# Decoder layer: causal attention, Fourier delay correlation and Sinkhorn stream mixing

A Trainium2 kernel in Tile, and a series of changes to it. Each change is traced through the code, then its result is given.

The first part projects four groups of four batches with weights and activations split into high and low float32r halves, and stores rotated queries, keys, values and context spectra in the DRAM tiles `qd`, `kd`, `vd` and `sd`. The second part runs one generator `batch(b)` per batch: attention with the row maxima subtracted through two extra contraction rows, the output projection, a correlation that keeps nine delays per channel, and the routing in `logits` and `branch`. When batch 6, 12 or 15 ends, `mixed` runs Sinkhorn for its group and adds the mixed streams to `out` by accumulating DMAs. A heap over the yielded times, with batches `PERIOD` apart, fixes only the order in which the code is traced. Tiles come from pools with few slots per tag, and tracked reads and writes of tiles order the engines and DMAs.

## The inputs

The reference program's inputs, by name, type and shape:

~~~text
x: float32 [16, 128, 1024]
ctx_4096: float32 [16, 128, 1024]
L0_attn_Wq: float32 [1024, 1024]
L0_attn_Wk: float32 [1024, 256]
L0_attn_Wv: float32 [1024, 256]
L0_attn_Wo: float32 [1024, 1024]
L0_ffn_W_res: float32 [16, 1024]
L0_ffn_W_pre: float32 [4, 1024]
L0_ffn_W_post: float32 [4, 1024]
L0_ffn_H_res_base: float32 [4, 4]
L0_ffn_H_pre_base: float32 [4]
L0_ffn_H_post_base: float32 [4]
L0_ffn_gate: float32 [1]
L0_ffn_W_branch: float32 [256, 256]
~~~

## The kernel

This version passes the check below.

~~~python
import heapq
import math
from contextlib import ExitStack
import numpy as np
import concourse.bass as bass
import concourse.tile as tile
from concourse import mybir
from concourse._compat import with_exitstack
FP = mybir.dt.float32
FR = mybir.dt.float32r
BF = mybir.dt.bfloat16
AF = mybir.ActivationFunctionType
ALU = mybir.AluOpType
AX = mybir.AxisListType
PSUM = bass.MemoryType.PSUM
DRAM = bass.MemoryType.DRAM
B, L, D = 16, 128, 1024
NK = D // 128
HD, NH, NKV = 32, 32, 8
TG = 4
W = TG * 128
NQKV = D + 2 * NKV * HD
ENDS = [7, 13, 16]
TOPK = 9
ITERS = 50
REFRESH = 7
TAU = 0.1
LN_EPS = 1e-5
RMS_EPS = 1.1920929e-07
PERIOD = 33
T_S, T_MX, T_M, T_ST, T_PT, T_SUM, T_DIV, T_OUT = 0, 3.29, 13.22, 1.0, 2.56, 54.8, 422239.83, 5.08
T_LN, T_X, T_DEL, T_TOP, T_WT, T_X2, T_DLD = 7.24, 5, 0, 9.35, 3.53, 2.3, 1.0
T_Z, T_ZT, T_LT, T_LOG, T_XP, T_XPT = 15, 2.82, 0.76, 8.03, 14.22, 1.18
SKS, MIXS = [45.0, 257.52, 400.81, 8, 8, 8], [11.22, 56.61, 24.78, 4, 4, 4]
NB = dict(mz=2, mx=1, hm=1, z=1, pt=4, xt=3, sv=2, s=2, P=2, qn=1, kept=2, corr=2, wT=2, ch=2, c=3, R=2)
HEAD = [[], [0], [1], [1, 0]]
SPEC = [[0, 0, 0, 0], [1, 1, 1, 1], [1, 1, 1, 1], [1, 1, 1, 1]]
BATCHES = 16
NF, SQ = 2, 0
XPA, YA = 0, 2
NEWT = 1
ACC, RSA = 1, 0
T_FILL, T_SPEC = 39.7, 24.48
REUSE, LNA = 'tile', 11
SKPS = [3, 0, 0, 0, 0, 0]
BIG = 3.0e38
NEG = -1.0e30
FIRST = ["ident", "cos", "sin", "f_c", "f_u"]
SECOND = ["mask", "f_k", "f_w", "g", "ge", "go", "sel"]
def constant_matrices():
    m = {}
    inv = (1.0 / np.float32(500000.0) ** (np.arange(0, HD, 2, dtype=np.float32) / np.float32(HD))).astype(np.float32)
    freqs = (np.arange(L, dtype=np.float32)[:, None] * inv[None]).astype(np.float32)
    m["cos"] = np.repeat(np.cos(freqs).T, 8, 0)
    m["sin"] = np.repeat(np.sin(freqs).T, 8, 0)
    p = np.arange(128)
    m["mask"] = np.where(p[None] > p[:, None], NEG, 0.0)
    m["ident"] = np.eye(128)
    t, f = np.arange(128)[:, None], np.arange(64)[None]
    sign = (-1.0) ** t
    even = 2 * np.pi * ((t * f) % 128) / 128
    odd = 2 * np.pi * ((t * (2 * f + 1)) % 256) / 256
    im = -np.sin(even)
    im[:, :1] = sign
    m["f_k"] = np.concatenate([np.cos(even), im], 1)
    m["f_c"] = m["f_k"].copy()
    m["f_c"][127, 0] += 128
    m["f_w"] = np.concatenate([np.cos(odd), -np.sin(odd)], 1)
    m["f_u"] = m["f_w"].copy()
    m["f_u"][127] -= m["f_w"].sum(0)
    g = np.concatenate([np.cos(even), -np.sin(even)], 1).T * 2 / 128
    g[0], g[64] = 0, sign[:, 0] / 128
    m["g"] = g
    ge = np.concatenate([np.cos(even), np.sin(even)], 1).T / 128
    ge[0], ge[64] = 1 / 256, sign[:, 0] / 256
    m["ge"] = ge
    m["go"] = np.concatenate([np.cos(odd), np.sin(odd)], 1).T / 128
    m["sel"] = (p[:, None] % 32 == p[None]) * 1.0
    return np.ascontiguousarray(np.stack([m[k] for k in FIRST + SECOND], 1).astype(np.float32))
def constant_tokens():
    return np.repeat(np.eye(32, dtype=np.float32), 4, 0)
@with_exitstack
def tile_decoder(ctx: ExitStack, tc, x, cx, wqkv, wo, wlog, base, gate, wb, mats, toks, zero, eye4, out):
    nc = tc.nc
    ACT, DVE, POOL, PE, SP = nc.scalar, nc.vector, nc.gpsimd, nc.tensor, nc.sync
    ACT.preload_act_table_set("natural_log_exp_and_others")
    MAXQ = ACT
    SPQ = (SP, ACT)[SQ]
    cpool = ctx.enter_context(tc.tile_pool(name="const", bufs=1))
    small = ctx.enter_context(tc.tile_pool(name="small", bufs=3))
    dram = ctx.enter_context(tc.tile_pool(name="dram", bufs=1, space=DRAM))
    ident = cpool.tile([128, 128], FP, name="ident")
    qd = [dram.tile([TG, 2, 4, 2, 128, 128], FP, name=f"qd{g}") for g in range(B // TG)]
    kd = [dram.tile([TG, 2, 2, 128, 128], FP, name=f"kd{g}") for g in range(B // TG)]
    vd = [dram.tile([128, 256], FP, name=f"vd{b}") for b in range(B)]
    sd = dram.tile([B, 2, 2, 128, D], FP, name="sd")
    def rsqrt(v, eps):
        ve = small.tile([128, 1], FP, name="ve")
        DVE.tensor_scalar_add(ve, v, eps)
        r = small.tile([128, 1], FP, name="r")
        ACT.activation(r, ve, AF.Ln)
        r0 = small.tile([128, 1], FP, name="r0")
        ACT.activation(r0, r, AF.Exp, scale=-0.5)
        h = small.tile([128, 1], FP, name="h")
        DVE.scalar_tensor_tensor(h, r0, ve, r0, ALU.mult, ALU.mult)
        DVE.tensor_scalar(h, h, -0.5, 1.5, ALU.mult, ALU.add)
        r1 = small.tile([128, 1], FP, name="r1")
        DVE.tensor_mul(r1, r0, h)
        return r1
    def layernorm(o, i):
        st = small.tile([128, 2, 6], FP, name="st")
        for n in range(2):
            DVE.bn_stats(st[:, n, :], i[:, n * 512 : (n + 1) * 512])
        mv = small.tile([128, 2], FP, name="mv")
        DVE.bn_aggr(mv, st)
        r = rsqrt(mv[:, 1:2], LN_EPS)
        DVE.tensor_scalar(o, i, mv[:, 0:1], r, ALU.subtract, ALU.mult)
        return mv[:, 1:2], r
    def layernorm_act(o, i, sums, norm):
        mean = small.tile([128, 1], FP, name="mean")
        DVE.tensor_scalar(mean, sums[:, 0:1], sums[:, 1:2], -1.0 / D, ALU.add, ALU.mult)
        var = small.tile([128, 1], FP, name="var")
        ACT.activation(o, i, AF.Square, bias=mean, accum_out=var)
        DVE.tensor_scalar_mul(var, var, 1.0 / D)
        r = rsqrt(var, LN_EPS)
        if norm:
            DVE.tensor_mul(mean, mean, r)
            ACT.activation(o, i, AF.Identity, bias=mean, scale=r)
        else:
            DVE.tensor_scalar(o, i, mean, r, ALU.add, ALU.mult)
        return var, r
    def over(a, n):
        return a.unsqueeze(2).to_broadcast([128, a.shape[1], n])
    def repeat(a, n):
        return a.unsqueeze(1).to_broadcast([128, n, a.shape[1]])
    context = ExitStack()
    p2 = context.enter_context(tc.tile_pool(name="att2", bufs=2, side="right"))
    ps_f = ctx.enter_context(tc.tile_pool(name="ps_f", bufs=3, space=PSUM))
    with ExitStack() as att:
        xp = att.enter_context(tc.tile_pool(name="xs", bufs=2))
        wp = att.enter_context(tc.tile_pool(name="w", bufs=1))
        ps_mm = att.enter_context(tc.tile_pool(name="ps_mm", bufs=5, space=PSUM))
        am = p2.tile([128, len(FIRST) - 1, 128], FP, name="am", bufs=1)
        A = {k: am[:, i, :] for i, k in enumerate(FIRST[1:])}
        wh = wp.tile([128, NK, NQKV], FR, name="wh")
        wl = wp.tile([128, NK, NQKV], FR, name="wl")
        nc.scalar.dma_start(out=ident, in_=mats[:, 0, :])
        nc.scalar.dma_start(out=am, in_=mats[:, 1 : len(FIRST), :])
        def weights(j, n):
            k, c = slice(n * 4, n * 4 + 4), slice(j * 256, (j + 1) * 256)
            raw = p2.tile([128, 4, 256], FP, name="raw", padded_shape=[128, 4, 256])
            (SP, nc.scalar)[n].dma_start(out=raw, in_=wqkv[j, n])
            ACT.copy(wh[:, k, c], raw)
            (DVE, POOL)[n].tensor_sub(wl[:, k, c], raw, wh[:, k, c].bitcast(FP))
        def transposed(b, xh, xl):
            xt = p2.tile([128, D], FP, name="xt")
            SP.dma_start(out=xt, in_=x[b])
            layernorm(xt, xt)
            at = slice(b % TG * 128, (b % TG + 1) * 128)
            for h in range(2):
                tp = ps_f.tile([128, 4, 128], FP, name="ps")
                for k in range(4):
                    PE.transpose(tp[:, k, :], xt[:, (4 * h + k) * 128 : (4 * h + k + 1) * 128], ident)
                ACT.copy(xh[h][:, :, at], tp)
                DVE.tensor_sub(xl[h][:, :, at], tp, xh[h][:, :, at].bitcast(FP))
        def spectra(b):
            cb = p2.tile([128, D], FP, name="raw")
            SP.dma_start(out=cb, in_=cx[b])
            for i, m in enumerate(("f_c", "f_u")):
                re, im = sd[b, i, 0], sd[b, i, 1]
                F = p2.tile([128, D], FP, name="F", bufs=NF)
                for n in range(2):
                    cols = slice(n * 512, (n + 1) * 512)
                    ps = ps_f.tile([128, 512], FP, name="ps")
                    PE.matmul(ps, lhsT=A[m], rhs=cb[:, cols], start=True, stop=True)
                    ACT.copy(F[:, cols], ps)
                SPQ.dma_start(out=re[0:64, :], in_=F[0:64, :])
                o = 1 - i
                if o:
                    SPQ.dma_start(out=re[64:65, :], in_=F[64:65, :])
                SPQ.dma_start(out=re[64 + o : 128, :], in_=F[o:64, :])
                for h in range(2):
                    SPQ.dma_start(out=im[64 * h + o : 64 * h + 64, :], in_=F[64 + o : 128, :])
        four = lambda a: a.rearrange("p (t l) -> p t l", t=TG)
        def rotated(xh, xl, col, d):
            xs = []
            for u in range(2):
                ps = ps_mm.tile([128, W], FP, name="mm")
                c = slice(col + u * 128, col + (u + 1) * 128)
                for k in range(NK):
                    h, r = xh[k // 4][:, k % 4, :], xl[k // 4][:, k % 4, :]
                    PE.matmul(ps, lhsT=wh[:, k, c], rhs=h, start=k == 0, stop=False)
                    PE.matmul(ps, lhsT=wh[:, k, c], rhs=r, start=False, stop=False)
                    PE.matmul(ps, lhsT=wl[:, k, c], rhs=h, start=False, stop=k == NK - 1)
                xs.append(ps)
            co, si = repeat(A["cos"], TG), repeat(A["sin"], TG)
            for u in range(2):
                a = p2.tile([128, W], FP, name="ra")
                DVE.tensor_mul(four(a), four(xs[0]), (co, si)[u])
                b = p2.tile([128, W], FP, name="rb")
                DVE.tensor_mul(four(b), four(xs[1]), (si, co)[u])
                POOL.tensor_tensor(a, a, b, (ALU.subtract, ALU.add)[u])
                hi = p2.tile([128, W], FR, name="hi")
                ACT.copy(hi, a)
                lo = p2.tile([128, W], FR, name="lo")
                POOL.tensor_sub(lo, a, hi.bitcast(FP))
                for i, o in enumerate((hi, lo)):
                    SP.dma_start(out=d[:, i, u].rearrange("b c t -> c b t"), in_=four(o.bitcast(FP)))
        def values(g, xh, xl):
            for t in range(TG):
                ps = ps_mm.tile([128, 256], FP, name="mm", padded_shape=[128, W])
                at = slice(t * 128, (t + 1) * 128)
                for k in range(NK):
                    h, r = xh[k // 4][:, k % 4, at], xl[k // 4][:, k % 4, at]
                    vh, vl = wh[:, k, D + 256 :], wl[:, k, D + 256 :]
                    PE.matmul(ps, lhsT=h, rhs=vh, start=k == 0, stop=False)
                    PE.matmul(ps, lhsT=r, rhs=vh, start=False, stop=False)
                    PE.matmul(ps, lhsT=h, rhs=vl, start=False, stop=k == NK - 1)
                v = p2.tile([128, 256], FP, name="v", bufs=1)
                ACT.copy(v, ps)
                SP.dma_start(out=vd[g * TG + t], in_=v)
        def tokens(g):
            xh = [xp.tile([128, 4, W], FR, name=f"xh{h}") for h in range(2)]
            xl = [xp.tile([128, 4, W], FR, name=f"xl{h}") for h in range(2)]
            for t in range(TG):
                transposed(g * TG + t, xh, xl)
                yield xh, xl
        done = [0]
        def more_spectra(n):
            for _ in range(n):
                if done[0] < B:
                    spectra(done[0])
                    done[0] += 1
        blocks = iter([(j, n) for j in (4, 5, 0, 1, 2, 3) for n in range(2)])
        def more_weights(n):
            for _ in range(n):
                if (j := next(blocks, None)) is not None:
                    weights(*j)
        SP.dma_start(out=sd[:, 0, 1, 0:128:64, :], in_=zero)
        for t, ahead in enumerate(tokens(0)):
            for what in HEAD[t]:
                (more_weights if what else more_spectra)(1)
        for g in range(B // TG):
            xh, xl = ahead
            coming = iter(tokens(g + 1) if g + 1 < B // TG else ())
            more_weights(2)
            rotated(xh, xl, D, kd[g])
            more_weights(2)
            values(g, xh, xl)
            for p in range(4):
                more_weights(2)
                rotated(xh, xl, p * 256, qd[g][:, :, p])
                more_spectra(SPEC[g][p])
                ahead = next(coming, None)
    wp = ctx.enter_context(tc.tile_pool(name="wo", bufs=1, reuse_waits=REUSE))
    q1 = ctx.enter_context(tc.tile_pool(name="seq1", bufs=1, reuse_waits=REUSE))
    q2 = ctx.enter_context(tc.tile_pool(name="seq2", bufs=2, reuse_waits=REUSE))
    q3 = ctx.enter_context(tc.tile_pool(name="seq3", bufs=3, reuse_waits=REUSE))
    late = []
    def q_late():
        if not late:
            more_spectra(B)
            context.close()
            late.append(ctx.enter_context(tc.tile_pool(name="late", bufs=1, side="right", reuse_waits=REUSE)))
        return late[0]
    sk = ctx.enter_context(tc.tile_pool(name="sink", bufs=1, reuse_waits=REUSE))
    ps_sc = ctx.enter_context(tc.tile_pool(name="ps_sc", bufs=2, space=PSUM, reuse_waits=REUSE))
    ps_av = ctx.enter_context(tc.tile_pool(name="ps_av", bufs=1, space=PSUM, reuse_waits=REUSE))
    ps_o = ctx.enter_context(tc.tile_pool(name="ps_o", bufs=1, space=PSUM, reuse_waits=REUSE))
    bm = wp.tile([128, len(SECOND), 128], FP, name="bm")
    M = {k: bm[:, i, :] for i, k in enumerate(SECOND)}
    base_sb = wp.tile([128, 24], FP, name="base_sb")
    gate_sb = wp.tile([128, 1], FP, name="gate_sb")
    toks_sb = wp.tile([128, 32], FP, name="toks_sb")
    eye_sb = wp.tile([128, 16], FP, name="eye_sb")
    wlog_sb = wp.tile([128, NK, 32], FP, name="wlog_sb")
    wb_sb = wp.tile([128, 2, 256], FP, name="wb_sb")
    woh = wp.tile([128, NK, D], FR, name="woh")
    wol = wp.tile([128, NK, D], FR, name="wol")
    identb = wp.tile([128, 128], BF, name="identb")
    maskb = wp.tile([128, 128], BF, name="maskb")
    ones = wp.tile([128, 32], FP, name="ones")
    KS = [wp.tile([98, NKV * 128], FR, name=f"ks{i}") for i in range(2)]
    SP.dma_start(out=bm, in_=mats[:, len(FIRST) :, :])
    nc.scalar.dma_start(out=base_sb, in_=base.partition_broadcast(128))
    nc.scalar.dma_start(out=gate_sb, in_=gate.partition_broadcast(128))
    nc.scalar.dma_start(out=toks_sb, in_=toks)
    nc.scalar.dma_start(out=eye_sb, in_=eye4.partition_broadcast(128))
    nc.scalar.dma_start(out=wlog_sb, in_=wlog.rearrange("(k p) n -> p k n", p=128))
    nc.scalar.dma_start(out=wb_sb, in_=wb.rearrange("(k p) n -> p k n", p=128))
    DVE.tensor_copy(identb, ident)
    DVE.tensor_copy(maskb, M["mask"])
    POOL.memset(ones, 1.0)
    NINTH = [wp.tile([128, 4, 8], FP, name=f"ninth{i}") for i in range(3)]
    for i in range(3):
        POOL.memset(NINTH[i], -BIG)
    turn = [0]
    two = wp.tile([128, 1], FP, name="two")
    POOL.memset(two, 2.0)
    for i in range(2):
        POOL.memset(KS[i][96:98, :].bitcast(FP), 1.0)
    def weights_out(c):
        raw = q2.tile([128, D], FP, name="sv", bufs=NB["sv"], padded_shape=[128, D])
        SP.dma_start(out=raw, in_=wo[c * 128 : (c + 1) * 128, :])
        ACT.copy(woh[:, c, :], raw)
        (DVE, POOL)[c % 2].tensor_sub(wol[:, c, :], raw, woh[:, c, :].bitcast(FP))
    sg = wp.tile([128, 1], FP, name="sg")
    DVE.tensor_scalar(sg, gate_sb, -1.0, 87.0, ALU.mult, ALU.min)
    ACT.activation(sg, sg, AF.Exp)
    DVE.tensor_scalar_add(sg, sg, 1.0)
    sig = wp.tile([128, 1], FP, name="sig")
    DVE.reciprocal(sig, sg)
    rest = wp.tile([128, 1], FP, name="rest")
    DVE.tensor_scalar(rest, sig, -1.0, 1.0, ALU.mult, ALU.add)
    diag = wp.tile([128, 16], FP, name="diag")
    DVE.tensor_scalar_mul(diag, eye_sb, rest)
    scale = 1.0 / math.sqrt(HD)
    def keys(b):
        g, t = divmod(b, TG)
        ks = KS[b % 2]
        rows = kd[g][t].rearrange("i u (d h) t -> i (u d) (h t)", h=8)
        for r, i in enumerate((0, 1, 0)):
            SP.dma_start(out=ks[32 * r : 32 * r + 32, :].bitcast(FP), in_=rows[i])
        return ks
    def queries(b, f):
        g, t = divmod(b, TG)
        qs = q2.tile([98, 2, 1024], FR, name="qs")
        rows = qd[g][t, :, 2 * f : 2 * f + 2].rearrange("i p u (d h) t -> i (u d) p (h t)", h=8)
        for r, i in enumerate((0, 0, 1)):
            SP.dma_start(out=qs[32 * r : 32 * r + 32].bitcast(FP), in_=rows[i])
        return qs.rearrange("r p c -> r (p c)")
    def maxima(b, ks, qs, f):
        mx = small.tile([128, 16], FP, name="mx")
        for s in range(4):
            g = 4 * f + s
            sc = ps_sc.tile([128, 4, 128], FP, name="sc")
            PE.matmul(sc, lhsT=identb, rhs=repeat(maskb, 4), start=True, stop=False)
            for j in range(4):
                h = 4 * s + j
                PE.matmul(
                    sc[:, j, :],
                    lhsT=qs[0:96, h * 128 : (h + 1) * 128],
                    rhs=ks[0:96, g * 128 : (g + 1) * 128],
                    start=False,
                    stop=j == 3,
                )
            DVE.tensor_reduce(mx[:, 4 * s : 4 * s + 4], sc, AX.X, ALU.max)
            yield T_S
        yield T_MX
        tp = ps_sc.tile([16, 128], FP, name="sc", padded_shape=[128, 512])
        PE.transpose(tp, mx, ident)
        nm = q2.tile([16, 2, 128], FR, name="nm")
        ACT.activation(nm[:, 0], tp, AF.Copy, scale=-1.0)
        DVE.scalar_tensor_tensor(nm[:, 1], tp, -1.0, nm[:, 0].bitcast(FP), ALU.mult, ALU.subtract)
        for i in range(2):
            MAXQ.dma_start(
                out=qs[96 + i : 97 + i, :].bitcast(FP).rearrange("i (h t) -> i h t", h=16), in_=nm[:, i].bitcast(FP)
            )
    def attended(b, ks, qs, v, f):
        pts = []
        for s in range(4):
            g = 4 * f + s
            st = ps_sc.tile([128, 512], FP, name="sc")
            PE.matmul(
                st, lhsT=ks[:, g * 128 : (g + 1) * 128], rhs=qs[:, s * 512 : (s + 1) * 512], start=True, stop=True
            )
            pt = q3.tile([128, 4, 128], FP, name="pt", bufs=NB["pt"])
            ACT.activation(pt.rearrange("p j t -> p (j t)"), st, AF.Exp, scale=scale)
            POOL.affine_select(
                pt, pt, pattern=[[0, 4], [1, 128]], compare_op=ALU.is_ge, fill=0.0, base=0, channel_multiplier=-1
            )
            pts.append(pt)
            yield T_ST
        yield T_PT
        sm = ps_av.tile([128, 512], FP, name="sm")
        for s, pt in enumerate(pts):
            PE.matmul(sm[32 * s : 32 * s + 32, :], lhsT=ones, rhs=pt, start=True, stop=True)
        av = ps_av.tile([128, 512], FP, name="av")
        for s, pt in enumerate(pts):
            n = (4 * f + s) * HD
            PE.matmul(av[32 * s : 32 * s + 32, :], lhsT=v[:, n : n + HD], rhs=pt, start=True, stop=True)
        R = q2.tile([128, 512], FP, name="R", bufs=NB["R"])
        ACT.activation(R, sm, AF.Ln)
        ACT.activation(R, R, AF.Exp, scale=-1.0)
        c = q2.tile([128, 512], FP, name="c", bufs=NB["c"])
        if NEWT == 0:
            DVE.tensor_mul(c, R, av)
        elif NEWT == 1:
            DVE.scalar_tensor_tensor(c, R, -1.0, sm, ALU.mult, ALU.mult)
            DVE.scalar_tensor_tensor(R, c, 2.0, R, ALU.add, ALU.mult)
            DVE.tensor_mul(c, R, av)
        elif NEWT == 3:
            e = q2.tile([128, 512], FP, name="e", bufs=1)
            DVE.tensor_mul(e, R, sm)
            DVE.tensor_mul(c, R, av)
            DVE.scalar_tensor_tensor(c, e, -2.0, c, ALU.add, ALU.mult)
        else:
            e = q2.tile([128, 512], FP, name="e", bufs=1)
            DVE.tensor_mul(e, R, sm)
            DVE.tensor_mul(c, R, av)
            if NEWT == 2:
                ACT.activation(e, e, AF.Identity, bias=two, scale=-1.0)
            else:
                POOL.tensor_scalar(e, e, -1.0, 2.0, ALU.mult, ALU.add)
            POOL.tensor_mul(c, c, e)
        ch = q2.tile([128, 512], FR, name="ch", bufs=NB["ch"])
        ACT.copy(ch, c)
        cl = q2.tile([128, 512], FR, name="cl", bufs=NB["ch"])
        POOL.tensor_sub(cl, c, ch.bitcast(FP))
        return ch, cl
    def added(xt, n, ps, sums, sign=1.0):
        o = xt[:, n * 512 : (n + 1) * 512]
        DVE.scalar_tensor_tensor(o, ps, sign, o, ALU.mult, ALU.add, accum_out=sums[:, n : n + 1])
    def projected_out(xt, cs, n, sums):
        cols = slice(n * 512, (n + 1) * 512)
        ps = ps_o.tile([128, 512], FP, name="o")
        for k in range(NK):
            h, r = (a[:, (k % 4) * 128 : (k % 4 + 1) * 128] for a in cs[k // 4])
            PE.matmul(ps, lhsT=h, rhs=woh[:, k, cols], start=k == 0, stop=False)
            PE.matmul(ps, lhsT=r, rhs=woh[:, k, cols], start=False, stop=False)
            PE.matmul(ps, lhsT=h, rhs=wol[:, k, cols], start=False, stop=k == NK - 1)
        added(xt, n, ps, sums, -1.0 if NEWT == 3 else 1.0)
    def cross(b, i, of, m, cols):
        ps = ps_f.tile([128, 512], FP, name="ps")
        PE.matmul(ps, lhsT=M[m], rhs=of, start=True, stop=True)
        v = q2.tile([128, 2, 512], FP, name="sv", bufs=NB["sv"], padded_shape=[128, 2, 512])
        SP.dma_start(out=v, in_=sd[b, i, :, :, cols].rearrange("r p c -> p r c"))
        s = q_late().tile([128, 512], FP, name="s", bufs=NB["s"])
        ACT.copy(s[0:64, :], ps[64:128, :])
        ACT.activation(s[64:128, :], ps[0:64, :], AF.Copy, scale=-1.0)
        P = q_late().tile([128, 512], FP, name="P", bufs=NB["P"])
        DVE.tensor_mul(P, v[:, 0, :], ps)
        POOL.tensor_mul(s, s, v[:, 1, :])
        POOL.tensor_add(P, P, s)
        return P
    def delays(b, qn, cols):
        P = cross(b, 0, qn[:, cols], "f_k", cols)
        yield T_X
        cps = ps_f.tile([128, 4, 128], FP, name="ps")
        for i in range(4):
            PE.matmul(cps[:, i, :], lhsT=P[:, i * 128 : (i + 1) * 128], rhs=M["g"], start=True, stop=True)
        corr = q2.tile([128, 4, 128], FP, name="corr", bufs=NB["corr"])
        ACT.copy(corr, cps)
        top = small.tile([128, 4, 8], FP, name="top")
        kept = q2.tile([128, 4, 128], FP, name="kept", bufs=NB["kept"])
        for i in range(4):
            DVE.max(top[:, i, :], corr[:, i, :])
            DVE.match_replace(kept[:, i, :], top[:, i, :], corr[:, i, :], -BIG)
        ninth = NINTH[turn[0] % len(NINTH)]
        turn[0] += 1
        DVE.tensor_reduce(ninth[:, :, 0], kept, AX.X, ALU.max)
        neg = small.tile([128, 4], FP, name="neg")
        POOL.tensor_scalar_mul(neg, top[:, :, 0], -1.0)
        ex = small.tile([128, 4, TOPK], FP, name="ex")
        DVE.tensor_sub(ex[:, :, 0:8], top, top[:, :, 0:1].to_broadcast([128, 4, 8]))
        DVE.tensor_sub(ex[:, :, 8], ninth[:, :, 0], top[:, :, 0])
        ACT.activation(ex, ex, AF.Exp)
        rs = small.tile([128, 4], FP, name="rs")
        DVE.tensor_reduce(rs, ex, AX.X, ALU.add)
        DVE.reciprocal(rs, rs)
        for i in range(4):
            DVE.match_replace(kept[:, i, :], ninth[:, i, :], kept[:, i, :], -BIG)
            ACT.activation(corr[:, i, :], corr[:, i, :], AF.Exp, bias=neg[:, i : i + 1])
            if RSA:
                ACT.activation(corr[:, i, :], corr[:, i, :], AF.Copy, scale=rs[:, i : i + 1])
        if not RSA:
            POOL.tensor_mul(corr, corr, over(rs, 128))
        DVE.scalar_tensor_tensor(kept, kept, -BIG, corr, ALU.is_equal, ALU.mult)
        return kept
    def delayed(b, xt, cols, kept, sums):
        tp = ps_f.tile([128, 4, 128], FP, name="ps")
        for i in range(4):
            PE.transpose(tp[:, i, :], kept[:, i, :], ident)
        wT = q_late().tile([128, 512], FP, name="wT", bufs=NB["wT"])
        ACT.copy(wT, tp.rearrange("p i l -> p (i l)"))
        yield T_WT
        pe = cross(b, 0, wT, "f_k", cols)
        yield T_X2
        po = cross(b, 1, wT, "f_w", cols)
        yield T_X
        o = ps_f.tile([128, 512], FP, name="ps")
        PE.matmul(o, lhsT=M["ge"], rhs=pe, start=True, stop=False)
        PE.matmul(o, lhsT=M["go"], rhs=po, start=False, stop=True)
        added(xt, cols.start // 512, o, sums)
    xd = [dram.tile([128, D], FP, name=f"xd{b}") for b in range(B)]
    zd = [dram.tile([128, D], FP, name=f"zd{b}") for b in range(B)]
    hd = [dram.tile([128, 4, 4], FP, name=f"hd{b}") for b in range(B)]
    def logits(b, xt, lg, sums):
        if YA == 2:
            SP.dma_start(out=out[b], in_=xt)
        z = q_late().tile([128, D], FP, name="z", bufs=NB["z"])
        var, r = layernorm_act(z, xt, sums, LNA & 8) if LNA & 2 else layernorm(z, xt)
        SP.dma_start(out=zd[b], in_=z)
        ms = small.tile([128, 1], FP, name="ms")
        DVE.scalar_tensor_tensor(ms, r, var, r, ALU.mult, ALU.mult)
        r = rsqrt(ms, RMS_EPS)
        yield T_Z
        zT = q_late().tile([128, NK, 128], FP, name="zT")
        for h in range(2):
            tp = ps_f.tile([128, 4, 128], FP, name="ps")
            for k in range(4):
                PE.transpose(tp[:, k, :], z[:, (4 * h + k) * 128 : (4 * h + k + 1) * 128], ident)
            ACT.copy(zT[:, 4 * h : 4 * h + 4, :], tp)
        yield T_ZT
        ps = ps_f.tile([128, 128], FP, name="ps", padded_shape=[128, 512])
        for k in range(NK):
            s = slice(32 * (k % 4), 32 * (k % 4) + 32)
            PE.matmul(ps[s, :], lhsT=wlog_sb[:, k, :], rhs=zT[:, k, :], start=k < 4, stop=k >= 4)
        lT = q1.tile([128, 128], FP, name="lT")
        ACT.copy(lT, ps)
        yield T_LT
        ps = ps_f.tile([128, 24], FP, name="ps", padded_shape=[128, 512])
        PE.matmul(ps, lhsT=lT, rhs=M["sel"][:, 0:24], start=True, stop=True)
        DVE.scalar_tensor_tensor(lg, ps, r, base_sb, ALU.mult, ALU.add)
        return z
    def branch(b, xt, z, lg):
        hp = small.tile([128, 2, 4], FP, name="hp")
        l4 = lg[:, 16:24].rearrange("p (k n) -> p k n", k=2)
        mx = small.tile([128, 2], FP, name="mx2")
        DVE.tensor_reduce(mx, l4, AX.X, ALU.max)
        DVE.tensor_sub(hp, l4, mx.unsqueeze(2).to_broadcast([128, 2, 4]))
        ACT.activation(hp, hp, AF.Exp)
        DVE.tensor_reduce(mx, hp, AX.X, ALU.add)
        rx = small.tile([128, 2], FP, name="rx")
        DVE.reciprocal(rx, mx)
        DVE.tensor_mul(hp, hp, rx.unsqueeze(2).to_broadcast([128, 2, 4]))
        xp = q_late().tile([128, 256], FP, name="xp")
        if XPA:
            xs = q_late().tile([128, 2, 256], FP, name="xs")
            ACT.activation(xp, z[:, 0:256], AF.Copy, scale=hp[:, 0, 0:1])
            for n in range(1, 4):
                o = xs[:, n % 2, :]
                ACT.activation(o, z[:, n * 256 : (n + 1) * 256], AF.Copy, scale=hp[:, 0, n : n + 1])
                POOL.tensor_add(xp, xp, o)
        else:
            DVE.tensor_scalar_mul(xp, z[:, 0:256], hp[:, 0, 0:1])
            for n in range(1, 4):
                DVE.scalar_tensor_tensor(xp, z[:, n * 256 : (n + 1) * 256], hp[:, 0, n : n + 1], xp, ALU.mult, ALU.add)
        yield T_XP
        tp = ps_f.tile([128, 2, 128], FP, name="ps", padded_shape=[128, 4, 128])
        for k in range(2):
            PE.transpose(tp[:, k, :], xp[:, k * 128 : (k + 1) * 128], ident)
        xpT = q_late().tile([128, 2, 128], FP, name="xpT")
        ACT.copy(xpT, tp)
        yield T_XPT
        ps = ps_f.tile([128, 256], FP, name="ps", padded_shape=[128, 512])
        for k in range(2):
            PE.matmul(ps, lhsT=xpT[:, k, :], rhs=wb_sb[:, k, :], start=k == 0, stop=k == 1)
        if YA:
            ys = q_late().tile([128, 4, 256], FP, name="mx", bufs=NB["mx"])
            for i in range(4):
                ACT.activation(ys[:, i, :], ps, AF.Copy, scale=hp[:, 1, i : i + 1])
            if YA == 2:
                POOL.dma_start(out=out[b], in_=ys.rearrange("p i c -> p (i c)"), accum_op=ALU.add)
                return
            POOL.tensor_add(xt, xt, ys.rearrange("p i c -> p (i c)"))
        else:
            for i in range(4):
                o = xt[:, i * 256 : (i + 1) * 256]
                DVE.scalar_tensor_tensor(o, ps, hp[:, 1, i : i + 1], o, ALU.mult, ALU.add)
        SP.dma_start(out=out[b] if ACC else xd[b], in_=xt)
    def sinkhorn(Z, n, gi):
        flat = lambda a: a.rearrange("p t i j -> p (t i) j")
        turned = lambda a: a.rearrange("p t i j -> p t j i")
        of_cols = lambda a: a.unsqueeze(2).to_broadcast([128, n, 4, 4])
        uv = sk.tile([128, 2, n, 4], FP, name=f"uv{gi % 2}")
        un, vn = uv[:, 0], uv[:, 1]
        P = sk.tile([128, n, 4, 4], FP, name=f"P{gi % 2}")
        for rows in (True, False):
            m = sk.tile([128, n, 4], FP, name=f"m{gi % 2}")
            m_over = over(m.rearrange("p t i -> p (t i)"), 4)
            l = sk.tile([128, n, 4], FP, name=f"l{gi % 2}")
            if rows:
                DVE.tensor_reduce(m, Z, AX.X, ALU.max)
                DVE.tensor_sub(flat(P), flat(Z), m_over)
            else:
                DVE.tensor_sub(flat(P), flat(Z), over(un.rearrange("p t i -> p (t i)"), 4))
                DVE.tensor_reduce(m, turned(P), AX.X, ALU.max)
                DVE.tensor_sub(P, P, of_cols(m))
            ACT.activation(P, P, AF.Exp)
            DVE.tensor_reduce(l, P if rows else turned(P), AX.X, ALU.add)
            ACT.activation(l, l, AF.Ln)
            DVE.tensor_add(un if rows else vn, m, l)
        assert (ITERS - 1) % REFRESH == 0
        for block in range((ITERS - 1) // REFRESH):
            DVE.tensor_sub(flat(P), flat(Z), over(un.rearrange("p t i -> p (t i)"), 4))
            DVE.tensor_sub(P, P, of_cols(vn))
            ACT.activation(P, P, AF.Exp)
            prod = sk.tile([128, 2, n, 4], FP, name=f"prod{gi % 2}", bufs=2)
            for it in range(REFRESH):
                s = sk.tile([128, 2, n, 4], FP, name=f"s{gi % 2}", bufs=2)
                r = sk.tile([128, 2, n, 4], FP, name=f"r{gi % 2}", bufs=2)
                DVE.tensor_reduce(s[:, 0], P, AX.X, ALU.add)
                DVE.reciprocal(r[:, 0], s[:, 0])
                (POOL if SKPS[gi] & 1 else DVE).tensor_mul(flat(P), flat(P), over(r[:, 0].rearrange("p t i -> p (t i)"), 4))
                DVE.tensor_reduce(s[:, 1], turned(P), AX.X, ALU.add)
                DVE.reciprocal(r[:, 1], s[:, 1])
                (POOL if SKPS[gi] & 2 else DVE).tensor_mul(P, P, of_cols(r[:, 1]))
                if it == 0:
                    POOL.tensor_copy(prod, s)
                else:
                    POOL.tensor_mul(prod, prod, s)
            if block < (ITERS - 1) // REFRESH - 1:
                ACT.activation(prod, prod, AF.Ln)
                DVE.tensor_add(uv, uv, prod)
            yield SKS[gi]
        return P
    def mixed(bs, lg):
        n, gi = len(bs), ENDS.index(bs[-1] + 1)
        Z = sk.tile([128, n, 4, 4], FP, name=f"Z{gi % 2}")
        DVE.tensor_scalar_mul(Z.rearrange("p t i j -> p t (i j)"), lg[:, :, 0:16], 1.0 / TAU)
        H = (yield from sinkhorn(Z, n, gi)).rearrange("p t i j -> p t (i j)")
        DVE.scalar_tensor_tensor(H, H, sig, repeat(diag, n), ALU.mult, ALU.add)
        HT = sk.tile([128, n, 4, 4], FP, name=f"HT{gi % 2}")
        POOL.tensor_copy(HT, H.rearrange("p t (i j) -> p t j i", i=4))
        for t, b in enumerate(bs):
            SP.dma_start(out=hd[b], in_=HT[:, t])
        yield 4
        for t, b in enumerate(bs):
            hs = small.tile([128, 4, 4], FP, name="hs")
            SP.dma_start(out=hs, in_=hd[b].rearrange("(k t) j i -> (t j) k i", k=4))
            z = q_late().tile([128, 4, 256], FP, name="mz", bufs=NB["mz"])
            SP.dma_start(out=z, in_=zd[b].rearrange("(k t) (j c) -> (t j) k c", k=4, j=4))
            xt = q_late().tile([128, 4, 256], FP, name="mx", bufs=NB["mx"])
            if not ACC:
                SP.dma_start(out=xt, in_=xd[b].rearrange("(k t) (j c) -> (t j) k c", k=4, j=4))
            hm = q_late().tile([128, 4, 32, 4], FP, name="hm", bufs=NB["hm"])
            POOL.tensor_mul(
                hm,
                hs.unsqueeze(2).to_broadcast([128, 4, 32, 4]),
                toks_sb.unsqueeze(1).unsqueeze(3).to_broadcast([128, 4, 32, 4]),
            )
            for h in range(2):
                ps = ps_f.tile([128, 2, 256], FP, name="ps")
                for k in range(2):
                    PE.matmul(
                        ps[:, k, :],
                        lhsT=hm[:, 2 * h + k].rearrange("p t i -> p (t i)"),
                        rhs=z[:, 2 * h + k, :],
                        start=True,
                        stop=True,
                    )
                if ACC:
                    ACT.copy(xt[:, 2 * h : 2 * h + 2, :], ps)
                else:
                    DVE.tensor_add(xt[:, 2 * h : 2 * h + 2, :], xt[:, 2 * h : 2 * h + 2, :], ps)
            o = out[b].rearrange("(k t) (j c) -> (t j) k c", k=4, j=4)
            if ACC:
                POOL.dma_start(out=o, in_=xt, accum_op=ALU.add)
            else:
                SP.dma_start(out=o, in_=xt)
            yield MIXS[gi]
    groups = [list(range(a, e)) for a, e in zip([0, *ENDS], ENDS)]
    cols = [slice(0, 512), slice(512, 1024)]
    lgs = {}
    def batch(b):
        if b == 0:
            for c in range(NK):
                weights_out(c)
        ks = keys(b)
        QS = []
        for f in range(2):
            QS.append(queries(b, f))
            yield from maxima(b, ks, QS[f], f)
        v = q2.tile([128, 256], FP, name="v")
        SP.dma_start(out=v, in_=vd[b])
        yield T_M
        cs = []
        for f in range(2):
            cs.append((yield from attended(b, ks, QS[f], v, f)))
        yield T_SUM
        xt = q_late().tile([128, D], FP, name="xt", bufs=NB["xt"])
        SP.dma_start(out=xt, in_=x[b])
        sums = small.tile([128, 2], FP, name="sums", bufs=8)
        for n in range(2):
            projected_out(xt, cs, n, sums)
            yield T_OUT
        qn = q_late().tile([128, D], FP, name="qn", bufs=NB["qn"])
        layernorm_act(qn, xt, sums, LNA & 4) if LNA & 1 else layernorm(qn, xt)
        yield T_LN
        kept = []
        for c in cols:
            kept.append((yield from delays(b, qn, c)))
            yield T_DEL
        yield T_TOP
        sums = small.tile([128, 2], FP, name="sums", bufs=8)
        for c, k in zip(cols, kept):
            yield from delayed(b, xt, c, k, sums)
        yield T_DLD
        bs = next(bs for bs in groups if b in bs)
        if b == bs[0]:
            lgs[bs[0]] = sk.tile([128, len(bs), 24], FP, name="lg", bufs=2)
        lg = lgs[bs[0]][:, b - bs[0], :]
        z = yield from logits(b, xt, lg, sums)
        yield T_LOG
        yield from branch(b, xt, z, lg)
        if b == bs[-1]:
            yield 0.0
            yield from mixed(bs, lgs[bs[0]])
    def fill():
        while done[0] < B and not late:
            more_spectra(1)
            yield T_SPEC
    flows = [(b * PERIOD, b, batch(b)) for b in range(BATCHES)] + [(T_FILL, B, fill())]
    heapq.heapify(flows)
    while flows:
        t, b, flow = heapq.heappop(flows)
        if (wait := next(flow, None)) is not None:
            heapq.heappush(flows, (t + wait, b, flow))
    if not late:
        more_spectra(B)
        context.close()
_OUT = ((B, L, D), np.float32)
def kernel(**inputs):
    import concourse.bacc as bacc
    from concourse.bass_utils import run_bass_kernel_spmd
    a = {k: np.asarray(v) for k, v in inputs.items()}
    wq = a["L0_attn_Wq"].reshape(D, 4, 8, 2, HD // 2).transpose(0, 1, 3, 4, 2).reshape(D, D)
    wk = a["L0_attn_Wk"].reshape(D, 8, 2, HD // 2).transpose(0, 2, 3, 1).reshape(D, 256)
    wo = a["L0_attn_Wo"].reshape(2, 4, 4, HD, D).transpose(0, 2, 1, 3, 4).reshape(D, D)
    wlog = np.concatenate([a["L0_ffn_W_res"], a["L0_ffn_W_pre"], a["L0_ffn_W_post"], np.zeros((8, D), np.float32)]).T
    base = np.concatenate(
        [a["L0_ffn_H_res_base"].reshape(-1), a["L0_ffn_H_pre_base"], a["L0_ffn_H_post_base"]]
    )
    given = {
        "x": a["x"],
        "cx": a["ctx_4096"],
        "wqkv": np.concatenate([wq, wk, a["L0_attn_Wv"]], 1).reshape(2, 4, 128, 6, 256).transpose(3, 0, 2, 1, 4),
        "wo": wo,
        "wlog": wlog,
        "base": base,
        "gate": a["L0_ffn_gate"],
        "wb": a["L0_ffn_W_branch"],
        "mats": constant_matrices(),
        "toks": constant_tokens(),
        "zero": np.zeros((B, 2, D), np.float32),
        "eye4": np.eye(4, dtype=np.float32).reshape(16),
    }
    nc = bacc.Bacc("TRN2", target_bir_lowering=False, num_devices=1)
    arrays, args = {}, []
    for name, v in given.items():
        v = np.ascontiguousarray(v)
        arrays[f"in_{name}"] = v
        args.append(nc.dram_tensor(f"in_{name}", v.shape, mybir.dt.from_np(v.dtype), kind="ExternalInput").ap())
    shape, dtype = _OUT
    args.append(nc.dram_tensor("out_0", shape, mybir.dt.from_np(np.dtype(dtype)), kind="ExternalOutput").ap())
    with tile.TileContext(nc, schedule_with_timeline_sim=True) as tc:
        tile_decoder(tc, *args)
    r = run_bass_kernel_spmd(nc, [arrays], core_ids=[0])
    return r.results[0]["out_0"]
~~~

## The check

Each version is built for the chip and then run in the instruction-level simulator with its race detector on. The run must end, and the outputs must be finite and agree with the reference within bounds. A version can fail by a data race (a PSUM bank conflict among them), a semaphore race, a deadlock, NaN or inf, wrong values, a read of memory that it has not written, or a refusal by the build. The simulator fills memory that was never written with NaN and refuses most reads of bytes that still belong to an earlier tile. Tile gives a tile its slot at its first write; tiles of one tag take their slots in the order in which the code first writes them, while other ready work may be reordered; a deadlock over slots is found when the kernel is built.

## Change 1, to the kernel above

~~~diff
--- before.py
+++ after.py
@@ -265,7 +265,7 @@
         return late[0]
     sk = ctx.enter_context(tc.tile_pool(name="sink", bufs=1, reuse_waits=REUSE))
     ps_sc = ctx.enter_context(tc.tile_pool(name="ps_sc", bufs=2, space=PSUM, reuse_waits=REUSE))
-    ps_av = ctx.enter_context(tc.tile_pool(name="ps_av", bufs=1, space=PSUM, reuse_waits=REUSE))
+    ps_av = ctx.enter_context(tc.tile_pool(name="ps_av", bufs=2, space=PSUM, reuse_waits=REUSE))
     ps_o = ctx.enter_context(tc.tile_pool(name="ps_o", bufs=1, space=PSUM, reuse_waits=REUSE))
     bm = wp.tile([128, len(SECOND), 128], FP, name="bm")
     M = {k: bm[:, i, :] for i, k in enumerate(SECOND)}
~~~

The change raises `bufs` of the PSUM pool `ps_av`, which holds the tags `sm` and `av`, from 1 to 2. Two things are to be checked: whether each `sm` and `av` keeps its slot until the last read of it in `attended`, and whether `ps_f`, `ps_sc`, `ps_av` and `ps_o`, all open together, fit in the eight PSUM banks.

`sm` is read by `ACT.activation(R, sm, AF.Ln)` and, with `NEWT = 1`, by the first `DVE.scalar_tensor_tensor`; `av` is read by `DVE.tensor_mul(c, R, av)`. These reads stand in the same call of `attended` that writes the tiles, and a slot passes on only after the last access to its tile. With two slots per tag each tile keeps its bytes until those reads, so this place holds.

`ps_f` has one tag, `ps`, at `bufs=3`. Its tiles hold 512 fp32 values per partition, by shape or by `padded_shape`: 2 KiB, one bank by the Trainium skill's page "PSUM — Partial Sum Buffer". `ps_mm` closed with `att`. `ps_sc` takes 2 banks for `sc`, so 8 - 3 - 2 = 3 are free where `ps_av` is opened.

`sm` and `av` are [128, 512] in `FP`, one bank per buffer, and two tags at two buffers ask for 4. With 1 for `ps_o` the sum is 10. The pool does not fit, and the build refuses it.

Verdict: the build refuses it.

Result: the version was refused by the build.

~~~text
ValueError: Not enough space for pool "ps_av" with 8 kb per partition, max_allocated=0 in MemoryType.PSUM. There was 3 banks left
  Pool allocated at kernel.py:268
  line 748, in kernel: tile_decoder(tc, *args)
~~~

## Change 2, to the kernel above

~~~diff
--- before.py
+++ after.py
@@ -84,7 +84,6 @@
     nc = tc.nc
     ACT, DVE, POOL, PE, SP = nc.scalar, nc.vector, nc.gpsimd, nc.tensor, nc.sync
     ACT.preload_act_table_set("natural_log_exp_and_others")
-    MAXQ = ACT
     SPQ = (SP, ACT)[SQ]
     cpool = ctx.enter_context(tc.tile_pool(name="const", bufs=1))
     small = ctx.enter_context(tc.tile_pool(name="small", bufs=3))
@@ -315,6 +314,7 @@
     diag = wp.tile([128, 16], FP, name="diag")
     DVE.tensor_scalar_mul(diag, eye_sb, rest)
     scale = 1.0 / math.sqrt(HD)
+    max_d = [[dram.tile([2, 16, 128], FP, name=f"mx{b}_{f}") for f in range(2)] for b in range(B)]
     def keys(b):
         g, t = divmod(b, TG)
         ks = KS[b % 2]
@@ -349,13 +349,13 @@
         yield T_MX
         tp = ps_sc.tile([16, 128], FP, name="sc", padded_shape=[128, 512])
         PE.transpose(tp, mx, ident)
-        nm = q2.tile([16, 2, 128], FR, name="nm")
-        ACT.activation(nm[:, 0], tp, AF.Copy, scale=-1.0)
-        DVE.scalar_tensor_tensor(nm[:, 1], tp, -1.0, nm[:, 0].bitcast(FP), ALU.mult, ALU.subtract)
-        for i in range(2):
-            MAXQ.dma_start(
-                out=qs[96 + i : 97 + i, :].bitcast(FP).rearrange("i (h t) -> i h t", h=16), in_=nm[:, i].bitcast(FP)
-            )
+        nh = q2.tile([16, 128], FR, name="nh")
+        ACT.activation(nh, tp, AF.Copy, scale=-1.0)
+        nl = q2.tile([16, 128], FR, name="nl")
+        DVE.scalar_tensor_tensor(nl, tp, -1.0, nh.bitcast(FP), ALU.mult, ALU.subtract)
+        for i, o in enumerate((nh, nl)):
+            SP.dma_start(out=max_d[b][f][i], in_=o.bitcast(FP))
+        SP.dma_start(out=qs[96:98, :].bitcast(FP), in_=max_d[b][f].rearrange("i h t -> i (h t)"))
     def attended(b, ks, qs, v, f):
         pts = []
         for s in range(4):
~~~

The change splits `nm` into `nh` and `nl` and sends the negated maxima to rows 96 and 97 of `qs` through the DRAM tile `max_d`, with all three DMAs on SP. Two things are to be checked: whether the load into `qs[96:98, :]` waits for both writes of `max_d[b][f]`, and whether `i h t` flattened to `i (h t)` matches the column order of `qs`.

Each `max_d[b][f]` is its own DRAM tile, one of 32. Two DMAs write it, `nh` into index 0 and `nl` into index 1, and one load reads it. All three are issued on SP, but the Trainium skill's page "DMA: Bandwidth & Descriptors" says that one queue does not order a read behind an earlier write; the full completion count does. Accesses to the tile are tracked, so the load depends on both writes and waits for both counts. The matmul into `st` reads rows 0 to 97 of `qs` and waits for the load in turn.

In `maxima`, `h = 4 * s + j` takes `qs` columns from `h * 128`, and its maximum lands in column `h` of `mx`. The transpose moves it to row `h`, column t of `tp`, with `h` from 0 to 15. Flattened to `i (h t)`, the value sits at column 128h + t, the column of its own query.

Rows 96 and 97 meet the 1.0 stored in `KS[i][96:98, :]`, so each score loses its own maximum.

Verdict: it passes the check.

Result: the version passed the check.

## Change 3, on top of change 2

~~~diff
--- before.py
+++ after.py
@@ -101,10 +101,10 @@
         r0 = small.tile([128, 1], FP, name="r0")
         ACT.activation(r0, r, AF.Exp, scale=-0.5)
         h = small.tile([128, 1], FP, name="h")
-        DVE.scalar_tensor_tensor(h, r0, ve, r0, ALU.mult, ALU.mult)
+        DVE.tensor_scalar(h, r0, ve, r0, ALU.mult, ALU.mult)
         DVE.tensor_scalar(h, h, -0.5, 1.5, ALU.mult, ALU.add)
         r1 = small.tile([128, 1], FP, name="r1")
-        DVE.tensor_mul(r1, r0, h)
+        DVE.tensor_scalar_mul(r1, r0, h)
         return r1
     def layernorm(o, i):
         st = small.tile([128, 2, 6], FP, name="st")
@@ -123,7 +123,7 @@
         DVE.tensor_scalar_mul(var, var, 1.0 / D)
         r = rsqrt(var, LN_EPS)
         if norm:
-            DVE.tensor_mul(mean, mean, r)
+            DVE.tensor_scalar_mul(mean, mean, r)
             ACT.activation(o, i, AF.Identity, bias=mean, scale=r)
         else:
             DVE.tensor_scalar(o, i, mean, r, ALU.add, ALU.mult)
@@ -492,7 +492,7 @@
         var, r = layernorm_act(z, xt, sums, LNA & 8) if LNA & 2 else layernorm(z, xt)
         SP.dma_start(out=zd[b], in_=z)
         ms = small.tile([128, 1], FP, name="ms")
-        DVE.scalar_tensor_tensor(ms, r, var, r, ALU.mult, ALU.mult)
+        DVE.tensor_scalar(ms, r, var, r, ALU.mult, ALU.mult)
         r = rsqrt(ms, RMS_EPS)
         yield T_Z
         zT = q_late().tile([128, NK, 128], FP, name="zT")
~~~

The change replaces four DVE tensor-tensor forms on `[128, 1]` operands by `tensor_scalar` and `tensor_scalar_mul`, which take those operands as per-partition scalars. Two things are to be checked: whether each new call computes the same product as the old one, and whether a scalar operand such as `h`, written by the DVE instruction just before, has landed before `tensor_scalar_mul(r1, r0, h)` reads it.

In `rsqrt` the old form computed `r0` times the scalar `ve`, then times the tensor `r0`. `DVE.tensor_scalar(h, r0, ve, r0, ALU.mult, ALU.mult)` takes the tensor `r0`, then the scalars `ve` and `r0`: the same two products in the same order. The call for `ms` does this with `r`, `var`, `r`, and the two `tensor_scalar_mul` calls are one product each. Every operand is [128, 1], so a per-partition scalar covers exactly the one element, and both scalars of an instruction are `FP`. The values are unchanged.

`h` is written by `DVE.tensor_scalar(h, h, -0.5, 1.5, ALU.mult, ALU.add)` and read as a scalar by the next DVE instruction. The Trainium skill's page "VectorE: DVE Perf Modes" states that such a scalar can be read stale without a semaphore between the two.

`h` is a pool tile, so the write and the read are recorded as a dependency and the read carries a wait on the write. `ve`, `r0`, `var` and `r` are tiles too, ordered by the same rule.

Verdict: it passes the check.

Result: the version passed the check.

## Change 4, to the kernel above

~~~diff
--- before.py
+++ after.py
@@ -546,19 +546,11 @@
         ps = ps_f.tile([128, 256], FP, name="ps", padded_shape=[128, 512])
         for k in range(2):
             PE.matmul(ps, lhsT=xpT[:, k, :], rhs=wb_sb[:, k, :], start=k == 0, stop=k == 1)
-        if YA:
-            ys = q_late().tile([128, 4, 256], FP, name="mx", bufs=NB["mx"])
+        if True:
+            ys = z.rearrange("p (i c) -> p i c", i=4)
             for i in range(4):
                 ACT.activation(ys[:, i, :], ps, AF.Copy, scale=hp[:, 1, i : i + 1])
-            if YA == 2:
-                POOL.dma_start(out=out[b], in_=ys.rearrange("p i c -> p (i c)"), accum_op=ALU.add)
-                return
-            POOL.tensor_add(xt, xt, ys.rearrange("p i c -> p (i c)"))
-        else:
-            for i in range(4):
-                o = xt[:, i * 256 : (i + 1) * 256]
-                DVE.scalar_tensor_tensor(o, ps, hp[:, 1, i : i + 1], o, ALU.mult, ALU.add)
-        SP.dma_start(out=out[b] if ACC else xd[b], in_=xt)
+            POOL.dma_start(out=out[b], in_=ys.rearrange("p i c -> p (i c)"), accum_op=ALU.add)
     def sinkhorn(Z, n, gi):
         flat = lambda a: a.rearrange("p t i j -> p (t i) j")
         turned = lambda a: a.rearrange("p t i j -> p t j i")
@@ -621,9 +613,6 @@
             SP.dma_start(out=hs, in_=hd[b].rearrange("(k t) j i -> (t j) k i", k=4))
             z = q_late().tile([128, 4, 256], FP, name="mz", bufs=NB["mz"])
             SP.dma_start(out=z, in_=zd[b].rearrange("(k t) (j c) -> (t j) k c", k=4, j=4))
-            xt = q_late().tile([128, 4, 256], FP, name="mx", bufs=NB["mx"])
-            if not ACC:
-                SP.dma_start(out=xt, in_=xd[b].rearrange("(k t) (j c) -> (t j) k c", k=4, j=4))
             hm = q_late().tile([128, 4, 32, 4], FP, name="hm", bufs=NB["hm"])
             POOL.tensor_mul(
                 hm,
@@ -640,15 +629,9 @@
                         start=True,
                         stop=True,
                     )
-                if ACC:
-                    ACT.copy(xt[:, 2 * h : 2 * h + 2, :], ps)
-                else:
-                    DVE.tensor_add(xt[:, 2 * h : 2 * h + 2, :], xt[:, 2 * h : 2 * h + 2, :], ps)
+                ACT.copy(z[:, 2 * h : 2 * h + 2, :], ps)
             o = out[b].rearrange("(k t) (j c) -> (t j) k c", k=4, j=4)
-            if ACC:
-                POOL.dma_start(out=o, in_=xt, accum_op=ALU.add)
-            else:
-                SP.dma_start(out=o, in_=xt)
+            POOL.dma_start(out=o, in_=z, accum_op=ALU.add)
             yield MIXS[gi]
     groups = [list(range(a, e)) for a, e in zip([0, *ENDS], ENDS)]
     cols = [slice(0, 512), slice(512, 1024)]
~~~

The change drops the `mx` tiles: `branch` writes its scaled outputs into `z`, and `mixed` copies its matmul results back into its `mz` tile, before the accumulating DMAs to `out`. Two things are to be checked: whether every earlier reader of `z`, the DMA to `zd` included, finishes before the overwrite, and whether the single `z` slot, held until `branch` ends, can pass to the next batch without a cycle.

`z` is read by `SP.dma_start(out=zd[b], in_=z)`, by eight `PE.transpose` calls and by the four DVE steps that build `xp`. All are traced before `ACT.activation(ys[:, i, :], ps, AF.Copy, scale=hp[:, 1, i : i + 1])`, so that write waits for them, the DMA's completion included, and `zd[b]` keeps the normalised values. In `mixed`, pass `h` multiplies quarters 2h and 2h + 1 of its `mz` tile and then overwrites just those two; pass 1 finds quarters 2 and 3 untouched.

From the first write of `z` to its last DMA the yields add up to 15 + 2.82 + 0.76 + 8.03 + 14.22 + 1.18 = 42.01. The next batch's `z` is traced at 33 and waits. Batch b still needs two `ps` tiles, at 40.83 and 42.01, and that tag is claimed in traced order.

The first `ps` that reads the next `z` is traced at 33 + 15 = 48. Every other `ps` traced from 33 to 42.01 comes from `delays` of batch b + 2, fed by its `qn`, or from `mixed`, fed by DRAM copies. Batch b finishes, and the slot passes on.

Verdict: it passes the check.

Result: the version passed the check.

## Change 5, on top of change 2

~~~diff
--- before.py
+++ after.py
@@ -28,17 +28,16 @@
 LN_EPS = 1e-5
 RMS_EPS = 1.1920929e-07
 PERIOD = 33
-T_S, T_MX, T_M, T_ST, T_PT, T_SUM, T_DIV, T_OUT = 0, 3.29, 13.22, 1.0, 2.56, 54.8, 422239.83, 5.08
+T_S, T_MX, T_M, T_ST, T_PT, T_SUM, T_DIV, T_OUT = 0, 3.29, 13.22, 1.0, 2.56, 46.8, 8.0, 5.08
 T_LN, T_X, T_DEL, T_TOP, T_WT, T_X2, T_DLD = 7.24, 5, 0, 9.35, 3.53, 2.3, 1.0
 T_Z, T_ZT, T_LT, T_LOG, T_XP, T_XPT = 15, 2.82, 0.76, 8.03, 14.22, 1.18
 SKS, MIXS = [45.0, 257.52, 400.81, 8, 8, 8], [11.22, 56.61, 24.78, 4, 4, 4]
-NB = dict(mz=2, mx=1, hm=1, z=1, pt=4, xt=3, sv=2, s=2, P=2, qn=1, kept=2, corr=2, wT=2, ch=2, c=3, R=2)
+NB = dict(mz=2, mx=1, hm=1, z=1, pt=4, xt=3, sv=2, s=2, P=2, qn=1, kept=2, corr=2, wT=2, ch=2, c=2, R=2)
 HEAD = [[], [0], [1], [1, 0]]
 SPEC = [[0, 0, 0, 0], [1, 1, 1, 1], [1, 1, 1, 1], [1, 1, 1, 1]]
 BATCHES = 16
 NF, SQ = 2, 0
 XPA, YA = 0, 2
-NEWT = 1
 ACC, RSA = 1, 0
 T_FILL, T_SPEC = 39.7, 24.48
 REUSE, LNA = 'tile', 11
@@ -294,8 +293,6 @@
     for i in range(3):
         POOL.memset(NINTH[i], -BIG)
     turn = [0]
-    two = wp.tile([128, 1], FP, name="two")
-    POOL.memset(two, 2.0)
     for i in range(2):
         POOL.memset(KS[i][96:98, :].bitcast(FP), 1.0)
     def weights_out(c):
@@ -314,6 +311,9 @@
     diag = wp.tile([128, 16], FP, name="diag")
     DVE.tensor_scalar_mul(diag, eye_sb, rest)
     scale = 1.0 / math.sqrt(HD)
+    sum_d, inv_d = (
+        [[dram.tile([4, 512], FP, name=f"{k}{b}_{f}") for f in range(2)] for b in range(B)] for k in ("sum", "inv")
+    )
     max_d = [[dram.tile([2, 16, 128], FP, name=f"mx{b}_{f}") for f in range(2)] for b in range(B)]
     def keys(b):
         g, t = divmod(b, TG)
@@ -356,7 +356,7 @@
         for i, o in enumerate((nh, nl)):
             SP.dma_start(out=max_d[b][f][i], in_=o.bitcast(FP))
         SP.dma_start(out=qs[96:98, :].bitcast(FP), in_=max_d[b][f].rearrange("i h t -> i (h t)"))
-    def attended(b, ks, qs, v, f):
+    def attended(b, ks, qs, v, f, todo, cs):
         pts = []
         for s in range(4):
             g = 4 * f + s
@@ -372,45 +372,38 @@
             pts.append(pt)
             yield T_ST
         yield T_PT
+        if f:
+            cs.append(divided(*todo.pop()))
         sm = ps_av.tile([128, 512], FP, name="sm")
         for s, pt in enumerate(pts):
             PE.matmul(sm[32 * s : 32 * s + 32, :], lhsT=ones, rhs=pt, start=True, stop=True)
+        sums = q2.tile([128, 512], FP, name="sums", bufs=1)
+        ACT.copy(sums, sm)
+        SP.dma_start(out=sum_d[b][f], in_=sums[0:128:32, :])
+        few = small.tile([128, 16], FP, name="few")
+        SP.dma_start(out=few, in_=sum_d[b][f].rearrange("s (p c) -> (s p) c", c=16))
         av = ps_av.tile([128, 512], FP, name="av")
         for s, pt in enumerate(pts):
             n = (4 * f + s) * HD
             PE.matmul(av[32 * s : 32 * s + 32, :], lhsT=v[:, n : n + HD], rhs=pt, start=True, stop=True)
+        inv = small.tile([128, 16], FP, name="inv")
+        DVE.reciprocal(inv, few)
+        SP.dma_start(out=inv_d[b][f].rearrange("s (p c) -> (s p) c", c=16), in_=inv)
         R = q2.tile([128, 512], FP, name="R", bufs=NB["R"])
-        ACT.activation(R, sm, AF.Ln)
-        ACT.activation(R, R, AF.Exp, scale=-1.0)
+        for s in range(4):
+            SP.dma_start(out=R[32 * s : 32 * s + 32, :], in_=inv_d[b][f][s].partition_broadcast(32))
+        todo.append((R, av))
+    def divided(R, av):
         c = q2.tile([128, 512], FP, name="c", bufs=NB["c"])
-        if NEWT == 0:
-            DVE.tensor_mul(c, R, av)
-        elif NEWT == 1:
-            DVE.scalar_tensor_tensor(c, R, -1.0, sm, ALU.mult, ALU.mult)
-            DVE.scalar_tensor_tensor(R, c, 2.0, R, ALU.add, ALU.mult)
-            DVE.tensor_mul(c, R, av)
-        elif NEWT == 3:
-            e = q2.tile([128, 512], FP, name="e", bufs=1)
-            DVE.tensor_mul(e, R, sm)
-            DVE.tensor_mul(c, R, av)
-            DVE.scalar_tensor_tensor(c, e, -2.0, c, ALU.add, ALU.mult)
-        else:
-            e = q2.tile([128, 512], FP, name="e", bufs=1)
-            DVE.tensor_mul(e, R, sm)
-            DVE.tensor_mul(c, R, av)
-            if NEWT == 2:
-                ACT.activation(e, e, AF.Identity, bias=two, scale=-1.0)
-            else:
-                POOL.tensor_scalar(e, e, -1.0, 2.0, ALU.mult, ALU.add)
-            POOL.tensor_mul(c, c, e)
+        DVE.tensor_mul(c, R, av)
         ch = q2.tile([128, 512], FR, name="ch", bufs=NB["ch"])
         ACT.copy(ch, c)
         cl = q2.tile([128, 512], FR, name="cl", bufs=NB["ch"])
         POOL.tensor_sub(cl, c, ch.bitcast(FP))
         return ch, cl
-    def added(xt, n, ps, sums, sign=1.0):
+    def added(xt, n, ps, sums):
         o = xt[:, n * 512 : (n + 1) * 512]
-        DVE.scalar_tensor_tensor(o, ps, sign, o, ALU.mult, ALU.add, accum_out=sums[:, n : n + 1])
+        DVE.scalar_tensor_tensor(o, ps, 1.0, o, ALU.mult, ALU.add, accum_out=sums[:, n : n + 1])
     def projected_out(xt, cs, n, sums):
         cols = slice(n * 512, (n + 1) * 512)
         ps = ps_o.tile([128, 512], FP, name="o")
@@ -419,7 +412,7 @@
             PE.matmul(ps, lhsT=h, rhs=woh[:, k, cols], start=k == 0, stop=False)
             PE.matmul(ps, lhsT=r, rhs=woh[:, k, cols], start=False, stop=False)
             PE.matmul(ps, lhsT=h, rhs=wol[:, k, cols], start=False, stop=k == NK - 1)
-        added(xt, n, ps, sums, -1.0 if NEWT == 3 else 1.0)
+        added(xt, n, ps, sums)
     def cross(b, i, of, m, cols):
         ps = ps_f.tile([128, 512], FP, name="ps")
         PE.matmul(ps, lhsT=M[m], rhs=of, start=True, stop=True)
@@ -665,9 +658,11 @@
         v = q2.tile([128, 256], FP, name="v")
         SP.dma_start(out=v, in_=vd[b])
         yield T_M
-        cs = []
+        cs, todo = [], []
         for f in range(2):
-            cs.append((yield from attended(b, ks, QS[f], v, f)))
+            yield from attended(b, ks, QS[f], v, f, todo, cs)
+        yield T_DIV
+        cs.append(divided(*todo.pop()))
         yield T_SUM
         xt = q_late().tile([128, D], FP, name="xt", bufs=NB["xt"])
         SP.dma_start(out=xt, in_=x[b])
~~~

The change computes softmax reciprocals on a compact tile routed through `sum_d` and `inv_d`, and moves the division into `divided`, called later, with `c` at two buffers. Two things are to be checked: whether the reshapes through `few` and `inv` return each sum to its own rows and columns of `R`, and whether each `av` and `R` can keep its slot until `divided` without a cycle of waits.

`ones` has 32 columns, so rows 32s to 32s + 31 of `sm` all hold the sums of s, and `sums[0:128:32, :]` sends one row of each to `sum_d[b][f]`. Column k of row s lands in `few` at partition 32s + k // 16, column k % 16. The store to `inv_d` uses the same pattern, so the reciprocal returns to row s, column k, and the broadcast puts row s on partitions 32s to 32s + 31 of `R`, where `av` holds s.

Counted from the start of `attended`, the first `av` is traced at 4 + 2.56 = 6.56. At 13.12 `divided` reads it, before the second is written; at 21.12 `divided` reads the second. The next batch claims `av` and `R` at 39.56.

`projected_out` is traced at 67.92 and 73.0, and both calls read both `ch` tiles, so the two `ch` slots are freed by the second. The next batch's `c` tiles, at 46.12 and 54.12, wait in the two `c` slots after reading `av`; another `c` comes at 79.12. `projected_out` takes `ch` and `cl` from its own batch, and 8.0 + 46.8 = 54.8 keeps it at its former times, so no circle forms.

Verdict: it passes the check.

Result: the version passed the check.

## Change 6, on top of change 5

~~~diff
--- before.py
+++ after.py
@@ -28,7 +28,7 @@
 LN_EPS = 1e-5
 RMS_EPS = 1.1920929e-07
 PERIOD = 33
-T_S, T_MX, T_M, T_ST, T_PT, T_SUM, T_DIV, T_OUT = 0, 3.29, 13.22, 1.0, 2.56, 46.8, 8.0, 5.08
+T_S, T_MX, T_M, T_ST, T_PT, T_SUM, T_DIV, T_OUT = 0, 3.29, 13.22, 1.0, 2.56, 54.8, 422239.83, 5.08
 T_LN, T_X, T_DEL, T_TOP, T_WT, T_X2, T_DLD = 7.24, 5, 0, 9.35, 3.53, 2.3, 1.0
 T_Z, T_ZT, T_LT, T_LOG, T_XP, T_XPT = 15, 2.82, 0.76, 8.03, 14.22, 1.18
 SKS, MIXS = [45.0, 257.52, 400.81, 8, 8, 8], [11.22, 56.61, 24.78, 4, 4, 4]
~~~

The change sets `T_SUM` to 54.8 and `T_DIV` to 422239.83, the latter being the wait yielded between a batch's second `attended` and its last `divided`. Two things are to be checked: whether `xt` and the other `q_late` tiles are traced only after `context` closes, and whether `av`, `R`, `c` and `ch` can pass between batches, in tracing order, without a cycle of waits.

`xt` is the first tile a batch takes from `q_late()`, after both `T_DIV` and `T_SUM`. `q_late` runs `more_spectra(B)` and `context.close()` before it opens `late`, so no such tile is traced while `context` is open. This place holds.

The last batch starts at 15 x 33 = 495, and each reaches the end of its second `attended` 32.92 later. All 16 therefore trace both `av` tiles and the first `divided` before batch 0, after 422239.83, traces its second. Write c(b, f) and av(b, f) for batch b and pass f: the tag `c` is claimed in the order c(0,0), c(1,0), up to c(15,0), and only then c(0,1).

`av` has one slot. av(0,1) holds it until `DVE.tensor_mul(c, R, av)` writes c(0,1). av(1,0) waits for that slot. c(1,0) multiplies av(1,0), so it waits too. c(0,1) may not be first written before c(1,0). Thus av(1,0) waits for c(0,1), c(0,1) for c(1,0), and c(1,0) for av(1,0). A free `c` slot does not break the circle.

Verdict: it deadlocks.

Result: the version deadlocked.

~~~text
DeadlockException: Deadlock detected!
Tile sv_6388 (needed by I-6389, InstDMACopy from kernel.py::420) is waiting for a slot of tag 'sv' (without tag= or offset=, a tile's tag is its name) of pool 'seq2' (bufs=2); all of that tag's slots are held by sv_6229, sv_6277.
Tile xt_6917 (needed by I-6918, InstDMACopy from kernel.py::668) is waiting for a slot of tag 'xt' (without tag= or offset=, a tile's tag is its name) of pool 'late' (bufs=3); all of that tag's slots are held by xt_6148, xt_6323, xt_6600.
Tile o_6177 (needed by I-6178, InstMatmult from kernel.py::412) is waiting for a slot of tag 'o' (without tag= or offset=, a tile's tag is its name) of pool 'ps_o' (bufs=1); all of that tag's slots are held by o_6151.
[cut]
~~~

## Change 7, on top of change 5

~~~diff
--- before.py
+++ after.py
@@ -263,7 +263,7 @@
         return late[0]
     sk = ctx.enter_context(tc.tile_pool(name="sink", bufs=1, reuse_waits=REUSE))
     ps_sc = ctx.enter_context(tc.tile_pool(name="ps_sc", bufs=2, space=PSUM, reuse_waits=REUSE))
-    ps_av = ctx.enter_context(tc.tile_pool(name="ps_av", bufs=1, space=PSUM, reuse_waits=REUSE))
+    ps_av = ctx.enter_context(tc.tile_pool(name="ps_av", bufs=2, space=PSUM, reuse_waits=REUSE))
     ps_o = ctx.enter_context(tc.tile_pool(name="ps_o", bufs=1, space=PSUM, reuse_waits=REUSE))
     bm = wp.tile([128, len(SECOND), 128], FP, name="bm")
     M = {k: bm[:, i, :] for i, k in enumerate(SECOND)}
~~~

The change gives the PSUM pool `ps_av` two buffers per tag instead of one, for `sm` and for the `av` that waits for `divided`. Two things are to be checked: whether the banks of `ps_f`, `ps_sc`, `ps_av` and `ps_o` add up to no more than PSUM holds, and whether each `av` stays in its slot until `divided` has read it.

`ps_f` has the single tag `ps` at `bufs=3`. Its tiles hold 512 fp32 values per partition, by shape or by `padded_shape`, which is 2 KiB or one bank, so the pool takes 3 banks and stays open on `ctx`. `ps_mm`, with 5, belongs to `att` and is closed when that block ends. `ps_sc` takes 2 for `sc`. Of eight banks, 3 are free at the line that opens `ps_av`.

`sm` and `av` are separate tags, each [128, 512] in `FP`, so each buffer of each tag is one bank. Two tags at `bufs=2` ask for 4 banks where 3 are free. `ps_o` needs 1 more for `o`, and 3 + 2 + 4 + 1 = 10 exceeds 8.

`av` is put into `todo` and read by `DVE.tensor_mul(c, R, av)` in `divided`. Its slot is held until that access, so its lifetime is sound with two slots. Lifetimes do not shrink the reservation, which `bufs` fixes. `ps_av` lacks one bank, and the build refuses the pool.

Verdict: the build refuses it.

Result: the version was refused by the build.

~~~text
ValueError: Not enough space for pool "ps_av" with 8 kb per partition, max_allocated=0 in MemoryType.PSUM. There was 3 banks left
  Pool allocated at kernel.py:266
  line 743, in kernel: tile_decoder(tc, *args)
~~~
